# A change to a kernel

A Trainium2 kernel in raw Bass. Each change is traced through the code before it is run; then its result is given, and at the end why.

## The inputs

From the reference program:

~~~python
kernel_name = 'mk_seq_preln_d1_jaxref_r8_078685'
_drawn_inputs = setup_inputs
def setup_inputs(seed: int=0):
    np.random.seed(seed)
    _w = jnp.asarray
    def _L0_attn_setup():
        import jax, jax.numpy as jnp
        import numpy as np
        E = 128
        H = 16
        D = E // H
        WIN = 32
        STRIDE = 128
        G = 1
        B = 2
        L = 4097
        key = jax.random.key(seed)
        ks = jax.random.split(key, 9)
        s = 0.02
        return {'hidden_states': jax.random.normal(ks[0], (B, L, E), jnp.float32), 'Wq': jax.random.normal(ks[1], (E, E), jnp.float32) * s, 'bq': jnp.zeros((E,), jnp.float32), 'Wk': jax.random.normal(ks[2], (E, E), jnp.float32) * s, 'bk': jnp.zeros((E,), jnp.float32), 'Wv': jax.random.normal(ks[3], (E, E), jnp.float32) * s, 'bv': jnp.zeros((E,), jnp.float32), 'Wo': jax.random.normal(ks[4], (E, E), jnp.float32) * s, 'bo': jnp.zeros((E,), jnp.float32)}
    _L0_attn_in = _L0_attn_setup()
    def _L0_ffn_setup():
        import jax, jax.numpy as jnp
        import numpy as np
        NUM_EXPERTS = 8
        TOP_K = 2
        key = jax.random.key(seed)
        ks = jax.random.split(key, 5)
        B, L, E, H, N = (2, 256, 128, 256, NUM_EXPERTS)
        return {'x': jax.random.normal(ks[0], (B, L, E), dtype=jnp.float32), 'gate_kernel': jax.random.normal(ks[1], (E, N), dtype=jnp.float32) / np.sqrt(E), 'w0_kernel': jax.random.normal(ks[2], (N, E, H), dtype=jnp.float32) / np.sqrt(E), 'w1_kernel': jax.random.normal(ks[3], (N, E, H), dtype=jnp.float32) / np.sqrt(E), 'wo_kernel': jax.random.normal(ks[4], (N, H, E), dtype=jnp.float32) / np.sqrt(H)}
    _L0_ffn_in = _L0_ffn_setup()
    _d = {'L0_attn_hidden_states': _L0_attn_in['hidden_states'], 'L0_attn_Wq': _L0_attn_in['Wq'], 'L0_attn_bq': _L0_attn_in['bq'], 'L0_attn_Wk': _L0_attn_in['Wk'], 'L0_attn_bk': _L0_attn_in['bk'], 'L0_attn_Wv': _L0_attn_in['Wv'], 'L0_attn_bv': _L0_attn_in['bv'], 'L0_attn_Wo': _L0_attn_in['Wo'], 'L0_attn_bo': _L0_attn_in['bo'], 'L0_ffn_gate_kernel': _L0_ffn_in['gate_kernel'], 'L0_ffn_w0_kernel': _L0_ffn_in['w0_kernel'], 'L0_ffn_w1_kernel': _L0_ffn_in['w1_kernel'], 'L0_ffn_wo_kernel': _L0_ffn_in['wo_kernel']}
    _x0 = _d['L0_attn_hidden_states']
    _d['L0_attn_hidden_states'] = jax.random.normal(jax.random.fold_in(jax.random.key(seed), 1), (32, 256, 128), dtype=_x0.dtype)
    del _x0
    return _d
def setup_inputs(seed=0):
    import zlib
    import numpy as np
    out = dict(_drawn_inputs(seed))
    spreads = {'L0_attn_bq': (0.0, 0.8),
     'L0_attn_bk': (0.0, 0.8),
     'L0_attn_bv': (0.0, 0.317),
     'L0_attn_bo': (0.0, 0.1)}
    factors = {'L0_attn_Wq': 8.0, 'L0_attn_Wk': 8.0, 'L0_attn_Wv': 3.586}
    for name, (base, spread) in spreads.items():
        noise = np.random.default_rng([zlib.crc32(name.encode()), seed]).standard_normal(out[name].shape)
        drawn = base * np.exp(spread * noise) if base else spread * noise
        out[name] = jnp.asarray(drawn.astype(out[name].dtype))
    for name, factor in factors.items():
        out[name] = (out[name] * factor).astype(out[name].dtype)
    return out
~~~

## The kernel

This version passes the check below. Parts that the changes do not touch are left out, as marked.

~~~python
import concourse.bass as bass
from concourse import mybir
from contextlib import ExitStack
def preln_attention_moe_kernel(
    nc: bass.Bass,
    x: bass.AP,
    wq: bass.AP,
    bq: bass.AP,
    wk: bass.AP,
    bk: bass.AP,
    wv: bass.AP,
    bv: bass.AP,
    wo: bass.AP,
    bo: bass.AP,
    gate: bass.AP,
    w0: bass.AP,
    w1: bass.AP,
    w2: bass.AP,
    out: bass.AP,
):
    fp32 = mybir.dt.float32
    fp32r = mybir.dt.float32r
# ... lines 23 to 25 left out
    ALU = mybir.AluOpType
    ACT = mybir.ActivationFunctionType
    AX = mybir.AxisListType
    NSEQ, SEQ, E = x.shape
    NE, _, H = w0.shape
    HEADS, D, WIN = 16, 8, 32
    SCALE = float(D) ** -0.5
    EPS = 1e-5
    P = 128
    NB = 4
    TOK = NB * P
    NTOK = NSEQ * SEQ
    NT = NTOK // TOK
    NC = NTOK // P
    NS = TOK // SEQ
    HC = H // P
    HG = HEADS // 4
    QC = WIN + 1
    GR = 32
    ROUND = 12582912.0
    NK = NE * (NE - 1) // 2
    SEG = 2 * NK
    XN, X1, WL, WH, NO, ROW = 0, E, 2 * E, 2 * E + 1, 2 * E + 2, 2 * E + 4
    BPC = NC + 1
    CROWS = BPC * P
    DUMMY = NK * BPC
    NROWS = (DUMMY + 1) * P
    MAXB = (NTOK + NK * (P - 1)) // P
    POS = 96
    FULL = NC - (NK - 1)
    RING = 8
    BATCHES = [(2 * i, 2 * i + 1) for i in range(NT // 2 - 1)] + [(NT - 2,), (NT - 1,)]
    MAXC = 2 * NB
    x_v = x.rearrange("s l e -> (s l) e").rearrange("(t j p) e -> t p j e", j=NB, p=P)
    out_rows = out.rearrange("s l e -> (s l) e")
    rows = nc.dram_tensor("class_rows", (NROWS, ROW), fp32).ap()
    ctx = ExitStack()
    with ctx:
        def sb(name, shape, dt=fp32):
            return ctx.enter_context(nc.sbuf_tensor(name, shape, dt))
        def pb(name, shape, dt=fp32):
            return ctx.enter_context(nc.psum_tensor(name, shape, dt))
        def sem(name):
            return ctx.enter_context(nc.semaphore(name))
        ident = sb("ident", [P, P])
        head_mask, head_rows = sb("head_mask", [P, GR]), sb("head_rows", [P, GR])
        in_group, group_rows = sb("in_group", [P, 4]), sb("group_rows", [P, HG])
        bq_group, bk_group = sb("bq_group", [P, 4]), sb("bk_group", [P, HG])
        half_power, eps = sb("half_power", [P, NB]), sb("eps", [P, NB])
        ones_row = sb("ones_row", [1, P])
        ones_b, before_b = sb("ones_b", [P, P], bf16), sb("before_b", [P, P], bf16)
        before = sb("before", [SEG, SEG])
        count_i, count_f = sb("count_i", [P, POS], i32), sb("count_f", [P, POS])
        part_i, part_f = sb("part_i", [P, 1], i32), sb("part_f", [P, 1])
        Wq, Wk, Wv, Wo, WkT = (sb(n, [P, E]) for n in ("Wq", "Wk", "Wv", "Wo", "WkT"))
        Bq, Bk, Bv = (sb(n, [P, 1]) for n in ("Bq", "Bk", "Bv"))
        bias_rows = sb("bias_rows", [2, E])
        has_bias = sb("has_bias", [2, 2, P])
        G = sb("G", [P, NE])
        W_in = sb("W_in", [P, NE, 2 * H])
        W01 = sb("W01", [P, NE, 2, 2 * H], fp32r)
        W2 = sb("W2", [P, NE, HC, E])
        XP = sb("XP", [P, NC, ROW])
        stats1, stats2 = sb("stats1", [P, NB, 6]), sb("stats2", [P, NB, 6])
        mv1, mv2 = sb("mv1", [P, NB, 2]), sb("mv2", [P, NB, 2])
        var1, var2 = sb("var1", [P, NB]), sb("var2", [P, NB])
        rstd1, rstd2 = sb("rstd1", [P, NB]), sb("rstd2", [P, NB])
        mr1, shift1 = sb("mr1", [P, NB]), sb("shift1", [P, NB])
        xn1 = sb("xn1", [P, 2, NB, E])
        xT, xT_win = sb("xT", [P, 2, TOK]), sb("xT_win", [P, NB, 4, WIN])
        q_first = sb("q_first", [P, NS])
        q_glob = sb("q_glob", [P, NS, GR])
        q_heads, k_groups = sb("q_heads", [P, NB, 4, WIN]), sb("k_groups", [P, NB, HG, WIN])
        v_heads = sb("v_heads", [P, 2, NB, E])
        U = sb("U", [P, NS * GR])
        gmax, gshift, gsum, grec = (sb(n, [NS * GR, 1]) for n in ("gmax", "gshift", "gsum", "grec"))
        pg, grec_diag = sb("pg", [NS * GR, SEQ]), sb("grec_diag", [NS * GR, NS * GR])
        pgT = sb("pgT", [P, 2, NS * GR])
        gmix = sb("gmix", [P, NS * GR])
        zmask, zctx = sb("zmask", [P, NS, GR]), sb("zctx", [P, NS])
        wmax = sb("wmax", [P, NB * HG])
        ws, wp, wpT = (sb(n, [P, TOK]) for n in ("ws", "wp", "wpT"))
        den_rec = sb("den_rec", [P, NB * WIN])
        C = sb("C", [P, NB, P])
        x2T = sb("x2T", [P, TOK])
        top, top_no = sb("top", [P, MAXC, 8]), sb("top_no", [P, MAXC, 8], u32)
        top_nof = sb("top_nof", [P, MAXC, 2])
        low, high, tri, cls = (sb(n, [P, MAXC]) for n in ("low", "high", "tri", "cls"))
        turned, gap, signed_gap, tanh_gap = (sb(n, [P, MAXC]) for n in ("turned", "gap", "signed_gap", "tanh_gap"))
        onehot = sb("onehot", [P, MAXC, NK], bf16)
        picked, rank = sb("picked", [P, MAXC, NK]), sb("rank", [P, MAXC])
        base = sb("base", [P, 2, NK])
        dst = sb("dst", [P, NC], u32)
        pad_rows = sb("pad_rows", [P, ROW])
        seg_col = sb("seg_col", [P, 16])
        vals = sb("vals", [P, 4])
        Z = sb("Z", [SEG, 2, POS])
# ... lines 123 to 125 left out
        block_experts = sb("block_experts", [POS, 2], i32)
        xg = sb("xg", [P, RING, ROW])
        x_hi, x_lo = sb("x_hi", [P, 2, P], fp32r), sb("x_lo", [P, 2, P], fp32r)
        sil, hid = sb("sil", [P, 2, 2, H]), sb("hid", [P, 2, 2, H])
        hT = sb("hT", [P, 2, 2 * H])
        y_out = sb("y_out", [P, RING, E])
        F = pb("F", [P, 8, TOK])
        UP = F[:, 0:4]
        x_in = [sem(f"x_in{t}") for t in range(NT)]
        small_in, moe_in = sem("small_in"), sem("moe_in")
        pool_consts, ident_ready, masks_ready, dve_consts = (
            sem(n) for n in ("pool_consts", "ident_ready", "masks_ready", "dve_consts"))
        wkT_done, wkT_ready, bias_done, bias_ready = (sem(n) for n in ("wkT_done", "wkT_ready", "bias_done", "bias_ready"))
        w_hi_ready, w_lo_ready = sem("w_hi_ready"), sem("w_lo_ready")
        (stats1_ready, scale1_ready, xn1_ready, T1_done, xT_ready, QK_done, q_first_ready, qk_ready,
         V_done, v_heads_ready, q_glob_ready, U_done, U_ready) = (
            sem(n) for n in ("stats1_ready", "scale1_ready", "xn1_ready", "T1_done", "xT_ready", "QK_done",
                             "q_first_ready", "qk_ready", "V_done", "v_heads_ready", "q_glob_ready", "U_done", "U_ready"))
        (S_done, G_done, ws_ready, gshift_ready, wp_ready, pg_ready, wpT_ready, diag_ready, PGT_done, pgT_ready,
         CT_done, C_ready, mix_done, gmix_ready, Z_done, zctx_ready, O_done, x1_ready) = (
            sem(n) for n in ("S_done", "G_done", "ws_ready", "gshift_ready", "wp_ready", "pg_ready", "wpT_ready",
                             "diag_ready", "PGT_done", "pgT_ready", "CT_done", "C_ready", "mix_done", "gmix_ready",
                             "Z_done", "zctx_ready", "O_done", "x1_ready"))
        stats2_ready, scale2_ready, xn2_ready, T2_done, x2T_ready, LG_done, top_ready = (
            sem(n) for n in ("stats2_ready", "scale2_ready", "xn2_ready", "T2_done", "x2T_ready", "LG_done", "top_ready"))
        onehot_ready, sgap_ready, tanh_ready, rank_done, dst_ready, base_ready = (
            sem(n) for n in ("onehot_ready", "sgap_ready", "tanh_ready", "rank_done", "dst_ready", "base_ready"))
        scattered, dummy_in, pads_in = sem("scattered"), sem("dummy_in"), sem("pads_in")
        cnt_done, n_ready, cum_done, Z_ready, table_done, table_ready = (
            sem(n) for n in ("cnt_done", "n_ready", "cum_done", "Z_ready", "table_done", "table_ready"))
        xg_in = [sem(f"xg_in{q}") for q in range(RING)]
        stored = [sem(f"stored{q}") for q in range(RING)]
        XT_done, x_hi_ready, x_lo_ready, UP_done, sil_ready, hid_ready, HT_done, hT_ready, Y_done, y_ready = (
            sem(n) for n in ("XT_done", "x_hi_ready", "x_lo_ready", "UP_done", "sil_ready", "hid_ready", "HT_done",
                             "hT_ready", "Y_done", "y_ready"))
        def need(eng, s, n):
            if n > 0:
                eng.wait_ge(s, n)
        def has(t):
            return 0 <= t < NT
        def tile_rows(t, c, n):
            return XP[:, t * NB:(t + 1) * NB, c:c + n]
        def batch_at(s):
            for m, tiles in enumerate(BATCHES):
                if tiles[-1] + 2 == s:
                    return m
            return None
        def chunks_of(m):
            return BATCHES[m][0] * NB, len(BATCHES[m]) * NB
        STEPS = NT + 2
        block = ctx.enter_context(nc.Block())
        @block.sync
        def _(sp):
            def load_x(t):
                sp.dma_start(tile_rows(t, X1, E), x_v[t]).then_inc(x_in[t], 16)
            def load_block(b):
                q = b % RING
                need(sp, stored[q], b // RING * 16)
                if b == FULL:
                    sp.wait_ge(pads_in, NK * 16)
                row = sp.value_load(block_row[b:b + 1, 0:1], min_val=0, max_val=DUMMY * P)
                sp.dma_start(xg[:, q], rows[bass.ds(row, P)]).then_inc(xg_in[q], 16)
            def pad_class(c):
                row = sp.value_load(pad_at[c:c + 1, 0:1], min_val=0, max_val=DUMMY * P)
                sp.dma_start(rows[bass.ds(row, P)], pad_rows[:]).then_inc(pads_in, 16)
            load_x(0)
            for to, src in ((Wq, wq), (Wk, wk), (Wv, wv), (Wo, wo), (G, gate)):
                sp.dma_start(to[:], src).then_inc(small_in, 16)
            for to, src in ((Bq, bq), (Bk, bk), (Bv, bv)):
                sp.dma_start(to[:], src.rearrange("(p o) -> p o", o=1)).then_inc(small_in, 16)
            sp.dma_start(bias_rows[1:2, :], bo.rearrange("(o e) -> o e", o=1)).then_inc(small_in, 16)
            for t in range(1, NT):
                load_x(t)
            sp.wait_ge(pool_consts, 1)
            sp.dma_start(rows[DUMMY * P:(DUMMY + 1) * P], pad_rows[:]).then_inc(dummy_in, 16)
            sp.wait_ge(dummy_in, 16)
            sp.wait_ge(table_ready, 1)
            sp.wait_ge(scattered, NC * 16)
            c = 0
            for b in range(MAXB):
                load_block(b)
                if b >= RING // 2 and c < NK:
                    pad_class(c)
                    pad_class(c + 1)
                    c += 2
            for q in range(RING):
                sp.wait_ge(stored[q], ((MAXB - 1 - q) // RING + 1) * 16)
        @block.gpsimd
        def _(pool):
            g = nc.gpsimd
            def scale1(t):
                pool.wait_ge(stats1_ready, t + 1)
                need(pool, xn1_ready, t)
                g.tensor_tensor(var1[:], mv1[:, :, 1], eps[:], ALU.add)
                pool.drain()
                g.tensor_tensor(rstd1[:], var1[:], half_power[:], ALU.pow)
                pool.drain()
                g.tensor_tensor(mr1[:], mv1[:, :, 0], rstd1[:], ALU.mult)
                pool.drain()
                g.tensor_scalar(shift1[:], mr1[:], -1.0, None, ALU.mult).then_inc(scale1_ready, 1)
            def scale2(t):
                pool.wait_ge(stats2_ready, t + 1)
                need(pool, xn2_ready, t)
                g.tensor_tensor(var2[:], mv2[:, :, 1], eps[:], ALU.add)
                pool.drain()
                g.tensor_tensor(rstd2[:], var2[:], half_power[:], ALU.pow).then_inc(scale2_ready, 1)
            def spread_q_first(t):
                pool.wait_ge(q_first_ready, t + 1)
                need(pool, G_done, t)
                g.tensor_tensor(q_glob[:], q_first[:].unsqueeze(2).broadcast_to([P, NS, GR]),
                                head_mask[:].unsqueeze(1).broadcast_to([P, NS, GR]), ALU.mult).then_inc(q_glob_ready, 1)
            def scatter(m, c):
                pool.wait_ge(dst_ready, m + 1)
                g.indirect_dma_start(rows, bass.IndirectOffsetOnAxis(ap=dst[:, c:c + 1], axis=0), XP[:, c], None,
                                     bounds_check=NROWS - 1, oob_is_err=False).then_inc(scattered, 16)
            def rest_weights(n):
                pool.wait_ge(w_hi_ready, n + 1)
                g.tensor_tensor(W01[:, n, 1], W_in[:, n], W01[:, n, 0], ALU.subtract).then_inc(w_lo_ready, 1)
            def store_block(b):
                q = b % RING
                pool.wait_ge(y_ready, b + 1)
                g.indirect_dma_start(out_rows, bass.IndirectOffsetOnAxis(ap=xg[:, q, NO:NO + 1].bitcast(u32), axis=0),
                                     y_out[:, q], None, bounds_check=NTOK - 1, oob_is_err=False).then_inc(stored[q], 16)
            g.memset(half_power[:], -0.5)
            g.memset(eps[:], EPS)
# ... lines 251 to 274 left out
            g.tensor_tensor(in_group[:], in_group[:], head_mask[:, 8:12], ALU.add)
            pool.drain()
            g.tensor_tensor(in_group[:], in_group[:], head_mask[:, 12:16], ALU.add)
            pool.drain()
            pool.wait_ge(small_in, 9 * 16)
            g.tensor_tensor(bq_group[:], in_group[:], Bq[:].broadcast_to([P, 4]), ALU.mult)
            g.tensor_tensor(bk_group[:], group_rows[:], Bk[:].broadcast_to([P, HG]), ALU.mult).then_inc(masks_ready, 1)
            g.memset(ones_row[:], 1.0)
            g.memset(ones_b[:], 1.0)
            g.memset(before_b[:], 1.0)
            g.memset(before[:], 1.0)
            g.memset(C[:], 0.0)
            g.memset(has_bias[:], 1.0)
            pool.drain()
            g.memset(has_bias[0:1, :, QC:P], 0.0)
            g.memset(has_bias[0:1, 1, 0:1], 0.0)
            g.affine_select(out=before_b[:], in_=before_b[:], compare_op=ALU.is_ge, fill=0.0, base=-1,
                            pattern=[[1, P]], channel_multiplier=-1)
            g.affine_select(out=before[:], in_=before[:], compare_op=ALU.is_ge, fill=0.0, base=-1,
                            pattern=[[1, SEG]], channel_multiplier=-1)
            g.iota(count_i[:], pattern=[[1, POS]], base=0, channel_multiplier=0)
            g.iota(part_i[:], pattern=[[0, 1]], base=0, channel_multiplier=1)
            g.iota(XP[:].bitcast(i32)[:, :, NO], pattern=[[P, NC]], base=0, channel_multiplier=1)
            g.memset(XP[:, :, NO + 1], 0.0)
            g.memset(pad_rows[:], 0.0)
            pool.drain()
            g.memset(pad_rows[:].bitcast(u32)[:, NO:NO + 1], NTOK).then_inc(pool_consts, 1)
            pending = []
            for s in range(STEPS):
# ... lines 304 to 315 left out
                m = batch_at(s)
                if m is not None:
                    c0, n = chunks_of(m)
                    pending += [(m, c) for c in range(c0, c0 + n)]
# ... lines 320 to 324 left out
        def _(act):
            s_ = nc.scalar
            def normalise1(t):
                act.wait_ge(scale1_ready, t + 1)
                need(act, mix_done, t - 1)
                for j in range(NB):
                    last = s_.activation(xn1[:, t % 2, j], XP[:, t * NB + j, X1:X1 + E], ACT.Identity,
                                         scale=rstd1[:, j:j + 1], bias=shift1[:, j:j + 1])
                last.then_inc(xn1_ready, 1)
            def keep_xT(t):
                act.wait_ge(T1_done, t + 1)
                need(act, G_done, t - 1)
                need(act, V_done, t)
                s_.activation(xT[:, t % 2], F[:, 0], ACT.Identity)
                win = F[:, 0].rearrange("p (j q) -> p j q", q=P)[:, :, 1:QC]
                s_.activation(xT_win[:], win.unsqueeze(2).broadcast_to([P, NB, 4, WIN]), ACT.Identity).then_inc(xT_ready, 1)
            def keep_qk(t):
                act.wait_ge(QK_done, t + 1)
                need(act, q_glob_ready, t)
                q = F[:, 0, 0:NB * QC].rearrange("p (j q) -> p j q", q=QC)
                k = F[:, 0, NB * QC:NB * QC + NB * WIN].rearrange("p (j q) -> p j q", q=WIN)
                s_.activation(q_first[:], q[:, 0:NB:2, 0], ACT.Identity, bias=Bq[:, 0:1]).then_inc(q_first_ready, 1)
                need(act, S_done, t)
                for i in range(4):
# ... lines 349 to 354 left out
            def keep_U(t):
                act.wait_ge(U_done, t + 1)
                need(act, G_done, t)
                s_.activation(U[:], F[:, 1, 0:NS * GR], ACT.Identity).then_inc(U_ready, 1)
            def exps(t):
                act.wait_ge(ws_ready, t + 1)
                need(act, wpT_ready, t)
                s_.activation(wp[:], ws[:], ACT.Exp, scale=SCALE).then_inc(wp_ready, 1)
                act.wait_ge(gshift_ready, t + 1)
                need(act, PGT_done, t)
                s_.activation(pg[:], F[0:NS * GR, 3, 0:SEQ], ACT.Exp, scale=SCALE, bias=gshift[:, 0:1],
                              accum_out=gsum[:, 0:1]).then_inc(pg_ready, 1)
            def keep_pgT(t):
                act.wait_ge(PGT_done, t + 1)
                need(act, mix_done, t)
                s_.activation(pgT[:], F[:, 3, SEQ:SEQ + 2 * NS * GR].rearrange("p (c r) -> p c r", c=2),
                              ACT.Identity).then_inc(pgT_ready, 1)
            def keep_mix(t):
                act.wait_ge(mix_done, t + 1)
                need(act, Z_done, t)
                s_.activation(gmix[:], F[:, 5, 0:NS * GR], ACT.Identity).then_inc(gmix_ready, 1)
            def keep_x2T(t):
                act.wait_ge(T2_done, t + 1)
                need(act, LG_done, t)
                s_.activation(x2T[:], F[:, 6], ACT.Identity).then_inc(x2T_ready, 1)
            def tanh(m):
                n = chunks_of(m)[1]
                act.wait_ge(sgap_ready, m + 1)
                s_.activation(tanh_gap[:, 0:n], signed_gap[:, 0:n], ACT.Tanh).then_inc(tanh_ready, 1)
            def keep_base(m):
                act.wait_ge(dst_ready, m + 1)
                s_.activation(base[:], F[:, 7, TOK - NK:TOK].unsqueeze(1).broadcast_to([P, 2, NK]),
                              ACT.Identity).then_inc(base_ready, 1)
            def split_weights(n):
                if n == 0:
                    act.wait_ge(moe_in, 3 * 16)
                s_.activation(W01[:, n, 0], W_in[:, n], ACT.Copy).then_inc(w_hi_ready, 1)
            def silu(b, e):
                act.wait_ge(UP_done, 2 * b + e + 1)
                need(act, hid_ready, 2 * b - 3 + e)
                s_.activation(sil[:, b % 2, e], UP[:, b % 2 * 2 + e, 0:H], ACT.Silu).then_inc(sil_ready, 1)
            def split_x(b):
                act.wait_ge(XT_done, b + 1)
                need(act, UP_done, 2 * (b - 1))
                s_.activation(x_hi[:, b % 2], F[:, 6, 0:P], ACT.Copy).then_inc(x_hi_ready, 1)
            def keep_hT(b):
                act.wait_ge(HT_done, b + 1)
                need(act, Y_done, b - 1)
                s_.activation(hT[:, b % 2], F[:, 4 + b % 2], ACT.Copy).then_inc(hT_ready, 1)
# ... lines 404 to 406 left out
            normalise1(0)
            act.wait_ge(wkT_done, 1)
            s_.activation(WkT[:], F[:, 5, 0:P], ACT.Identity).then_inc(wkT_ready, 1)
            act.wait_ge(bias_done, 1)
            s_.activation(bias_rows[0:1, :], F[0:1, 6, 0:E], ACT.Identity).then_inc(bias_ready, 1)
            act.wait_ge(masks_ready, 1)
            for s in range(STEPS):
# ... lines 414 to 429 left out
                m = batch_at(s)
                if m is not None:
                    tanh(m)
                if has(s + 1):
                    normalise1(s + 1)
                if m is not None:
                    keep_base(m)
            split_x(0)
# ... lines 438 to 446 left out
        def _(dve):
            v = nc.vector
            def statistics(t, stats, mv, ready):
                for j in range(NB):
                    v.bn_stats(stats[:, j], XP[:, t * NB + j, X1:X1 + E])
                dve.drain()
                for j in range(NB):
                    last = v.bn_aggr(mv[:, j], stats[:, j])
                last.then_inc(ready, 1)
            def statistics1(t):
                dve.wait_ge(x_in[t], 16)
                need(dve, scale1_ready, t)
                statistics(t, stats1, mv1, stats1_ready)
            def statistics2(t):
                need(dve, scale2_ready, t)
                dve.drain()
                statistics(t, stats2, mv2, stats2_ready)
            def normalise2(t):
                dve.wait_ge(scale2_ready, t + 1)
                for j in range(NB):
                    last = v.tensor_scalar(XP[:, t * NB + j, XN:XN + E], XP[:, t * NB + j, X1:X1 + E],
                                           mv2[:, j, 0:1], rstd2[:, j:j + 1], ALU.subtract, ALU.mult)
                last.then_inc(xn2_ready, 1)
            def spread_v(t):
                dve.wait_ge(V_done, t + 1)
                need(dve, CT_done, t - 1)
                v.tensor_tensor(v_heads[:, t % 2].rearrange("p w (c r) -> p (w c) r", r=GR),
                                F[:, 1].rearrange("p (w r) -> p w r", r=GR),
                                head_rows[:].unsqueeze(1).broadcast_to([P, NB * HG, GR]), ALU.mult).then_inc(v_heads_ready, 1)
            def window_scores(t):
                dve.wait_ge(S_done, t + 1)
                need(dve, wp_ready, t)
                sc = F[:, 2].rearrange("p (b k) -> p b k", k=WIN)
                v.tensor_reduce(wmax[:], sc, AX.X, ALU.max)
                dve.drain()
                v.tensor_tensor(ws[:].rearrange("p (b k) -> p b k", k=WIN), sc,
                                wmax[:].unsqueeze(2).broadcast_to([P, HG * NB, WIN]), ALU.subtract).then_inc(ws_ready, 1)
            def global_scores(t):
                dve.wait_ge(G_done, t + 1)
                need(dve, pg_ready, t)
                v.tensor_reduce(gmax[:], F[0:NS * GR, 3, 0:SEQ], AX.X, ALU.max)
                dve.drain()
                v.tensor_scalar(gshift[:], gmax[:], -SCALE, None, ALU.mult).then_inc(gshift_ready, 1)
            def turn_probs(t):
                dve.wait_ge(wp_ready, t + 1)
                need(dve, CT_done, t)
                v.transpose(wpT[:], wp[:]).then_inc(wpT_ready, 1)
                dve.wait_ge(pg_ready, t + 1)
                need(dve, PGT_done, t)
                v.reciprocal(grec[:], gsum[:])
                dve.drain()
                n = NS * GR
                v.tensor_scalar(grec_diag[:], ident[0:n, 0:n], grec[:, 0:1], None, ALU.mult).then_inc(diag_ready, 1)
            def window_context(t):
                dve.wait_ge(CT_done, t + 1)
                need(dve, O_done, t)
                n = NB * WIN
                v.reciprocal(den_rec[:], F[:, 4, n:2 * n])
                dve.drain()
                v.tensor_tensor(C[:, :, 1:QC], F[:, 4, 0:n].rearrange("p (w q) -> p w q", q=WIN),
                                den_rec[:].rearrange("p (w q) -> p w q", q=WIN), ALU.mult).then_inc(C_ready, 1)
            def global_context(t):
                dve.wait_ge(Z_done, t + 1)
                n = NS * GR
                v.tensor_tensor(zmask[:], F[:, 5, n:2 * n].rearrange("p (s h) -> p s h", s=NS),
                                head_mask[:].unsqueeze(1).broadcast_to([P, NS, GR]), ALU.mult)
                dve.drain()
                v.tensor_reduce(C[:, 0:NB:2, 0], zmask[:], AX.X, ALU.add).then_inc(zctx_ready, 1)
            def add_attention(t):
                dve.wait_ge(O_done, t + 1)
                dve.wait_ge(xn1_ready, t + 1)
                v.tensor_tensor(tile_rows(t, X1, E), tile_rows(t, X1, E),
                                F[:, 5].rearrange("p (j e) -> p j e", e=E), ALU.add).then_inc(x1_ready, 1)
            def top_two(t, c):
                dve.wait_ge(LG_done, t + 1)
                for j in range(NB):
                    v.max(top[:, c + j], F[:, 6, j * NE:(j + 1) * NE])
                dve.drain()
                for j in range(NB):
                    last = v.max_index(top_no[:, c + j], top[:, c + j], F[:, 6, j * NE:(j + 1) * NE])
                last.then_inc(top_ready, 1)
            def classes(m):
# ... lines 529 to 531 left out
                v.tensor_copy(top_nof[:, 0:n], top_no[:, 0:n, 0:2])
                v.tensor_tensor(gap[:, 0:n], top[:, 0:n, 0], top[:, 0:n, 1], ALU.subtract)
                dve.drain()
                a, b = top_nof[:, 0:n, 0], top_nof[:, 0:n, 1]
# ... lines 536 to 543 left out
                dve.drain()
                v.tensor_tensor(onehot[:, 0:n], count_f[:, 0:NK].unsqueeze(1).broadcast_to([P, n, NK]),
                                cls[:, 0:n].unsqueeze(2).broadcast_to([P, n, NK]), ALU.is_equal).then_inc(onehot_ready, 1)
            def places(m):
                c0, n = chunks_of(m)
                dve.wait_ge(tanh_ready, m + 1)
                v.tensor_scalar(XP[:, c0:c0 + n, WL], tanh_gap[:, 0:n], 0.5, 0.5, ALU.mult, ALU.add)
                v.tensor_scalar(XP[:, c0:c0 + n, WH], tanh_gap[:, 0:n], -0.5, 0.5, ALU.mult, ALU.add)
                dve.wait_ge(rank_done, m + 1)
                v.tensor_tensor(picked[:, 0:n], F[:, 7, 0:n * NK].rearrange("p (j c) -> p j c", c=NK), onehot[:, 0:n], ALU.mult)
                dve.drain()
                v.tensor_reduce(rank[:, 0:n], picked[:, 0:n], AX.X, ALU.add)
                dve.drain()
                v.scalar_tensor_tensor(dst[:, c0:c0 + n], cls[:, 0:n], float(CROWS), rank[:, 0:n], ALU.mult, ALU.add).then_inc(dst_ready, 1)
            (c_cls, c_part, c_full, c_t, c_hi, c_lo, c_65, c_cnt, c_fl, c_rem, c_n, c_blk, c_cum, c_end, c_a, c_b) = (
                seg_col[:, i:i + 1] for i in range(16))
            def segments():
                v.tensor_copy(count_f[:], count_i[:])
                v.tensor_copy(part_f[:], part_i[:])
                dve.drain()
                v.tensor_scalar(c_part, part_f[:], float(NK), None, ALU.is_ge)
                dve.drain()
                v.scalar_tensor_tensor(c_cls, c_part, -float(NK), part_f[:], ALU.mult, ALU.add)
                v.tensor_scalar(c_full, c_part, -1.0, 1.0, ALU.mult, ALU.add)
                v.memset(c_hi, 1.0)
                dve.drain()
                for h in range(2, NE):
                    v.scalar_tensor_tensor(c_t, c_cls, float(h * (h - 1) // 2), c_hi, ALU.is_ge, ALU.add)
                    dve.drain()
                    v.tensor_copy(c_hi, c_t)
                    dve.drain()
                v.scalar_tensor_tensor(c_a, c_hi, -1.0, c_hi, ALU.add, ALU.mult)
                dve.drain()
                v.scalar_tensor_tensor(c_lo, c_a, -0.5, c_cls, ALU.mult, ALU.add)
                v.tensor_scalar(c_65, c_cls, float(BPC), None, ALU.mult)
                v.memset(vals[:, 3:4], 1.0)
                dve.drain()
                v.tensor_copy(vals[:, 1:2], c_lo)
                v.tensor_copy(vals[:, 2:3], c_hi).then_inc(dve_consts, 1)
            def queue():
                r = slice(0, SEG)
                dve.wait_ge(cnt_done, 1)
                v.tensor_copy(c_cnt[r], F[r, 6, 0:1])
                dve.drain()
                v.tensor_scalar(c_a[r], c_cnt[r], 1.0 / P, -(P - 1) / (2.0 * P), ALU.mult, ALU.add)
                dve.drain()
                v.tensor_scalar(c_b[r], c_a[r], ROUND, None, ALU.add)
                dve.drain()
                v.tensor_scalar(c_fl[r], c_b[r], -ROUND, None, ALU.add)
                dve.drain()
                v.scalar_tensor_tensor(c_rem[r], c_fl[r], -float(P), c_cnt[r], ALU.mult, ALU.add)
                v.tensor_tensor(c_t[r], c_fl[r], c_full[r], ALU.mult)
                v.tensor_tensor(c_a[r], c_fl[r], c_part[r], ALU.mult)
                dve.drain()
                v.scalar_tensor_tensor(c_b[r], c_rem[r], 0.0, c_part[r], ALU.is_gt, ALU.mult)
                v.tensor_tensor(c_blk[r], c_a[r], c_65[r], ALU.add)
                dve.drain()
                v.tensor_tensor(c_n[r], c_b[r], c_t[r], ALU.add).then_inc(n_ready, 1)
                v.scalar_tensor_tensor(pad_at[:], c_65[r], float(P), c_cnt[r], ALU.mult, ALU.add)
                dve.wait_ge(cum_done, 1)
                v.tensor_copy(c_cum[r], F[r, 6, 1:2])
                dve.drain()
                v.tensor_tensor(c_end[r], c_cum[r], c_n[r], ALU.add)
                v.tensor_scalar(Z[:, 0], count_f[r, :], c_cum[r], None, ALU.is_ge)
                v.tensor_tensor(c_a[r], c_blk[r], c_cum[r], ALU.subtract)
                dve.drain()
                v.scalar_tensor_tensor(Z[:, 1], count_f[r, :], c_end[r], Z[:, 0], ALU.is_lt, ALU.mult)
                v.tensor_scalar(vals[r, 0:1], c_a[r], -float(DUMMY), None, ALU.add).then_inc(Z_ready, 1)
                dve.wait_ge(table_done, 1)
                v.tensor_copy(table_f[:], F[0:POS, 6, 4:8])
                dve.drain()
                v.scalar_tensor_tensor(c_a[0:POS], table_f[:, 3:4], part_f[0:POS], table_f[:, 0:1], ALU.mult, ALU.add)
                v.tensor_copy(block_experts[:], table_f[:, 1:3])
                dve.drain()
                v.tensor_scalar(block_row[:], c_a[0:POS], float(DUMMY), float(P), ALU.add, ALU.mult).then_inc(table_ready, 1)
            def product(b, e):
                q = b % RING
                if e == 0:
                    dve.wait_ge(xg_in[q], b // RING * 16 + 16)
                dve.wait_ge(sil_ready, 2 * b + e + 1)
                need(dve, HT_done, b - 1)
                v.scalar_tensor_tensor(hid[:, b % 2, e], sil[:, b % 2, e], xg[:, q, WL + e:WL + e + 1],
                                       UP[:, b % 2 * 2 + e, H:2 * H], ALU.mult, ALU.mult).then_inc(hid_ready, 1)
            def rest_x(b):
                dve.wait_ge(x_hi_ready, b + 1)
                v.tensor_tensor(x_lo[:, b % 2], F[:, 6, 0:P], x_hi[:, b % 2], ALU.subtract).then_inc(x_lo_ready, 1)
            def keep_y(b):
                q = b % RING
                dve.wait_ge(Y_done, b + 1)
                v.tensor_tensor(y_out[:, q], xg[:, q, X1:X1 + E], F[:, 7, 0:E], ALU.add).then_inc(y_ready, 1)
            statistics1(0)
            dve.wait_ge(pool_consts, 1)
            segments()
            for s in range(STEPS):
                m = batch_at(s)
                if has(s - 1):
                    window_scores(s - 1)
                    global_scores(s - 1)
                if has(s - 2):
                    normalise2(s - 2)
                if has(s - 1):
                    turn_probs(s - 1)
                if has(s):
                    spread_v(s)
                if has(s - 2):
                    tile = s - 2
                    single = tile >= NT - 2
                    top_two(tile, 0 if single else tile % 2 * NB)
                if has(s - 1):
                    window_context(s - 1)
                if m is not None:
                    classes(m)
                if has(s - 1):
                    global_context(s - 1)
                if has(s + 1):
                    statistics1(s + 1)
                if m is not None:
                    places(m)
                if has(s - 1):
# ... lines 663 to 675 left out
        def _(pe):
            mm = nc.tensor.matmul
            def turn_x1(t):
                pe.wait_ge(xn1_ready, t + 1)
                need(pe, qk_ready, t)
                for j in range(NB):
                    last = nc.tensor.transpose(F[:, 0, j * P:(j + 1) * P], xn1[:, t % 2, j], ident[:])
                last.then_inc(T1_done, 1)
            def project_qk(t):
                pe.wait_ge(xT_ready, t + 1)
                xw = xT[:, t % 2].rearrange("p (j q) -> p j q", q=P)
                nq = NB * QC
                mm(F[:, 0, 0:nq], Wq[:], xw[:, :, 0:QC], start=True, stop=True)
                mm(F[:, 0, nq:nq + NB * WIN], Wk[:], xw[:, :, 1:QC], start=True, stop=True).then_inc(QK_done, 1)
            def project_v(t):
                need(pe, U_ready, t)
                for w in range(NB):
                    last = mm(F[:, 1, w * E:(w + 1) * E], xT_win[:, w].rearrange("p g k -> p (g k)"), Wv[:], start=True, stop=True)
                last.then_inc(V_done, 1)
            def fold_keys(t):
                pe.wait_ge(q_glob_ready, t + 1)
                pe.wait_ge(v_heads_ready, t + 1)
                if t == 0:
                    pe.wait_ge(wkT_ready, 1)
                mm(F[:, 1, 0:NS * GR], WkT[:], q_glob[:].rearrange("p s h -> p (s h)"), start=True, stop=True).then_inc(U_done, 1)
            def score_windows(t):
                pe.wait_ge(qk_ready, t + 1)
                need(pe, ws_ready, t)
                for w in range(NB):
                    last = mm(F[:, 2, w * P:(w + 1) * P], q_heads[:, w].rearrange("p g q -> p (g q)"),
                              k_groups[:, w].rearrange("p c k -> p (c k)"), start=True, stop=True)
                last.then_inc(S_done, 1)
            def score_global(t):
                pe.wait_ge(U_ready, t + 1)
                need(pe, pgT_ready, t)
                mm(F[0:NS * GR, 3, 0:SEQ], q_glob[:].rearrange("p s h -> p (s h)"), Bk[:].broadcast_to([P, SEQ]),
                   start=True, stop=False)
                for b in range(NS):
                    last = mm(F[b * GR:(b + 1) * GR, 3, 0:SEQ], U[:, b * GR:(b + 1) * GR],
                              xT[:, t % 2, b * SEQ:(b + 1) * SEQ], start=False, stop=True)
                last.then_inc(G_done, 1)
            def turn_global_probs(t):
                pe.wait_ge(pg_ready, t + 1)
                pe.wait_ge(diag_ready, t + 1)
                n = NS * GR
                for c in range(SEQ // P):
                    last = mm(F[:, 3, SEQ + c * n:SEQ + (c + 1) * n], pg[:, c * P:(c + 1) * P], grec_diag[:], start=True, stop=True)
                last.then_inc(PGT_done, 1)
            def window_context(t):
                pe.wait_ge(wpT_ready, t + 1)
                need(pe, C_ready, t)
                wt = wpT[:].rearrange("p (w c q) -> p w c q", c=HG, q=WIN)
                for w in range(NB):
                    for c in range(HG):
                        mm(F[32 * c:32 * (c + 1), 4, w * WIN:(w + 1) * WIN], v_heads[:, t % 2, w, 32 * c:32 * (c + 1)],
                           wt[:, w, c], start=True, stop=True)
                n = NB * WIN
                for c in range(HG):
                    last = mm(F[32 * c:32 * (c + 1), 4, n:2 * n], head_rows[:], wt[:, :, c], start=True, stop=True)
                last.then_inc(CT_done, 1)
            def mix_global(t):
                pe.wait_ge(pgT_ready, t + 1)
                need(pe, x1_ready, t)
                for b in range(NS):
                    for c in range(SEQ // P):
                        last = mm(F[:, 5, b * GR:(b + 1) * GR], xn1[:, t % 2, b * 2 + c], pgT[:, c, b * GR:(b + 1) * GR],
                                  start=(c == 0), stop=(c == SEQ // P - 1))
                last.then_inc(mix_done, 1)
            def project_mix(t):
                pe.wait_ge(gmix_ready, t + 1)
                n = NS * GR
                mm(F[:, 5, n:2 * n], Wv[:], gmix[:], start=True, stop=True).then_inc(Z_done, 1)
            def project_out(t):
                pe.wait_ge(C_ready, t + 1)
                pe.wait_ge(zctx_ready, t + 1)
                if t == 0:
                    pe.wait_ge(bias_ready, 1)
                for j in range(NB):
                    mm(F[:, 5, j * E:(j + 1) * E], C[:, j], Wo[:], start=True, stop=False)
                    last = mm(F[:, 5, j * E:(j + 1) * E], has_bias[:, j % 2], bias_rows[:], start=False, stop=True)
                last.then_inc(O_done, 1)
            def turn_x2(t):
                pe.wait_ge(xn2_ready, t + 1)
                need(pe, top_ready, t)
                if t == 0:
                    pe.wait_ge(bias_ready, 1)
                for j in range(NB):
                    last = nc.tensor.transpose(F[:, 6, j * P:(j + 1) * P], XP[:, t * NB + j, XN:XN + E], ident[:])
                last.then_inc(T2_done, 1)
            def score_experts(t):
                pe.wait_ge(x2T_ready, t + 1)
                for j in range(NB):
                    last = mm(F[:, 6, j * NE:(j + 1) * NE], x2T[:, j * P:(j + 1) * P], G[:], start=True, stop=True)
                last.then_inc(LG_done, 1)
            def rank_tokens(m):
# ... lines 771 to 774 left out
                R = F[:, 7, 0:n * NK].rearrange("p (j c) -> p j c", c=NK)
                mm(R, before_b[:], onehot[:, 0:n], start=True, stop=False)
                for d in range(1, n):
                    mm(R[:, d:n], ones_b[:], onehot[:, 0:n - d], start=False, stop=(d == n - 1 and m == 0))
                if m > 0:
                    mm(R, ones_row[:], base[0:1, 0].unsqueeze(1).broadcast_to([1, n, NK]), start=False, stop=True)
                total = F[:, 7, TOK - NK:TOK]
                for j in range(n):
                    last = mm(total, ones_b[:], onehot[:, j], start=(j == 0), stop=(j == n - 1 and m == 0))
                if m > 0:
                    last = mm(total, ones_row[:], base[0:1, 0], start=False, stop=True)
                last.then_inc(rank_done, 1)
            def queue():
                pe.wait_ge(base_ready, len(BATCHES))
                pe.wait_ge(top_ready, NT)
                mm(F[0:SEG, 6, 0:1], base[0:1].rearrange("p r c -> p (r c)"), ones_row[:, 0:1], start=True, stop=True).then_inc(cnt_done, 1)
                pe.wait_ge(n_ready, 1)
                mm(F[0:SEG, 6, 1:2], before[:], seg_col[0:SEG, 10:11], start=True, stop=True).then_inc(cum_done, 1)
                pe.wait_ge(Z_ready, 1)
                mm(F[0:POS, 6, 4:8], Z[:, 1], vals[0:SEG, :], start=True, stop=True).then_inc(table_done, 1)
                pe.wait_ge(table_ready, 1)
                pe.wait_ge(w_lo_ready, NE)
            def turn_x(b):
                q = b % RING
                pe.wait_ge(xg_in[q], b // RING * 16 + 16)
                need(pe, x_lo_ready, b)
                nc.tensor.transpose(F[:, 6, 0:P], xg[:, q, XN:XN + E], ident[:]).then_inc(XT_done, 1)
            def up(b):
# ... lines 803 to 806 left out
                for e in range(2):
                    hi = w01[:, bass.ds(experts[e] * (4 * H), 2 * H)]
                    lo = w01[:, bass.ds(experts[e] * (4 * H) + 2 * H, 2 * H)]
                    to = UP[:, b % 2 * 2 + e]
                    mm(to, x_hi[:, b % 2], hi, start=True, stop=False)
                    mm(to, x_hi[:, b % 2], lo, start=False, stop=False)
                    mm(to, x_lo[:, b % 2], hi, start=False, stop=True).then_inc(UP_done, 1)
                return experts
            def turn_h(b):
                pe.wait_ge(hid_ready, 2 * b + 2)
                need(pe, hT_ready, b - 1)
                for e in range(2):
                    for c in range(HC):
                        i = e * HC + c
                        last = nc.tensor.transpose(F[:, 4 + b % 2, i * P:(i + 1) * P], hid[:, b % 2, e, c * P:(c + 1) * P], ident[:])
                last.then_inc(HT_done, 1)
            def down(b, experts):
                pe.wait_ge(hT_ready, b + 1)
                need(pe, y_ready, b)
                w2_ = W2[:].rearrange("p n c e -> p (n c e)")
                for e in range(2):
                    for c in range(HC):
                        i = e * HC + c
                        last = mm(F[:, 7, 0:E], hT[:, b % 2, i * P:(i + 1) * P],
                                  w2_[:, bass.ds(experts[e] * (HC * E) + c * E, E)],
                                  start=(i == 0), stop=(i == 2 * HC - 1))
                last.then_inc(Y_done, 1)
            pe.wait_ge(ident_ready, 1)
            turn_x1(0)
            pe.wait_ge(small_in, 9 * 16)
            nc.tensor.transpose(F[:, 5, 0:P], Wk[:], ident[:]).then_inc(wkT_done, 1)
            mm(F[0:1, 6, 0:E], Bv[:], Wo[:], start=True, stop=True).then_inc(bias_done, 1)
            pe.wait_ge(pool_consts, 1)
            for s in range(STEPS):
# ... lines 841 to 877 left out
_INS = ['L0_attn_hidden_states', 'L0_attn_Wq', 'L0_attn_bq', 'L0_attn_Wk', 'L0_attn_bk', 'L0_attn_Wv', 'L0_attn_bv',
        'L0_attn_Wo', 'L0_attn_bo', 'L0_ffn_gate_kernel', 'L0_ffn_w0_kernel', 'L0_ffn_w1_kernel', 'L0_ffn_wo_kernel']
def kernel(**inputs):
# ... lines 881 to 886 left out
    for name in _INS:
        a = _np.ascontiguousarray(inputs[name])
        arrays[f"in_{name}_dram"] = a
        args.append(nc.dram_tensor(f"in_{name}_dram", a.shape, _mybir.dt.from_np(a.dtype), kind="ExternalInput").ap())
    shape = tuple(inputs['L0_attn_hidden_states'].shape)
    args.append(nc.dram_tensor("out_0_dram", shape, _mybir.dt.float32, kind="ExternalOutput").ap())
# ... lines 893 to 896 left out
~~~

## The check

Each version is built for the chip and then run in the instruction-level simulator with its race detector on. The run must end, and the outputs must be finite and agree with the reference within bounds. A version can fail by a data race, a semaphore race, a deadlock, NaN or inf, wrong values, a read of memory that it has not written, or a refusal by the build. The simulator fills memory that was never written with NaN and refuses most reads of bytes that still belong to an earlier tile.

## Change 1, to the kernel above

~~~diff
--- before.py
+++ after.py
@@ -80,7 +80,8 @@
         Wq, Wk, Wv, Wo, WkT = (sb(n, [P, E]) for n in ("Wq", "Wk", "Wv", "Wo", "WkT"))
         Bq, Bk, Bv = (sb(n, [P, 1]) for n in ("Bq", "Bk", "Bv"))
         bias_rows = sb("bias_rows", [2, E])
-        has_bias = sb("has_bias", [2, 2, P])
+        bias_left, bias_parts = sb("bias_left", [2, E]), sb("bias_parts", [2, 3, E], bf16)
+        bias6, has_bias = sb("bias6", [6, E], bf16), sb("has_bias", [6, 2, P], bf16)
         G = sb("G", [P, NE])
         W_in = sb("W_in", [P, NE, 2 * H])
         W01 = sb("W01", [P, NE, 2, 2 * H], fp32r)
@@ -98,7 +99,7 @@
         q_heads, k_groups = sb("q_heads", [P, NB, 4, WIN]), sb("k_groups", [P, NB, HG, WIN])
         v_heads = sb("v_heads", [P, 2, NB, E])
         U = sb("U", [P, NS * GR])
-        gmax, gshift, gsum, grec = (sb(n, [NS * GR, 1]) for n in ("gmax", "gshift", "gsum", "grec"))
+        gmax, gtop, gshift, gsum, grec = (sb(n, [NS * GR, 1]) for n in ("gmax", "gtop", "gshift", "gsum", "grec"))
         pg, grec_diag = sb("pg", [NS * GR, SEQ]), sb("grec_diag", [NS * GR, NS * GR])
         pgT = sb("pgT", [P, 2, NS * GR])
         gmix = sb("gmix", [P, NS * GR])
@@ -106,7 +107,7 @@
         wmax = sb("wmax", [P, NB * HG])
         ws, wp, wpT = (sb(n, [P, TOK]) for n in ("ws", "wp", "wpT"))
         den_rec = sb("den_rec", [P, NB * WIN])
-        C = sb("C", [P, NB, P])
+        C = sb("C", [P, NB, QC])
         x2T = sb("x2T", [P, TOK])
         top, top_no = sb("top", [P, MAXC, 8]), sb("top_no", [P, MAXC, 8], u32)
         top_nof = sb("top_nof", [P, MAXC, 2])
@@ -135,7 +136,8 @@
         small_in, moe_in = sem("small_in"), sem("moe_in")
         pool_consts, ident_ready, masks_ready, dve_consts = (
             sem(n) for n in ("pool_consts", "ident_ready", "masks_ready", "dve_consts"))
-        wkT_done, wkT_ready, bias_done, bias_ready = (sem(n) for n in ("wkT_done", "wkT_ready", "bias_done", "bias_ready"))
+        wkT_done, wkT_ready, bias_done, bias_ready, parts_ready, bias_in = (
+            sem(n) for n in ("wkT_done", "wkT_ready", "bias_done", "bias_ready", "parts_ready", "bias_in"))
         w_hi_ready, w_lo_ready = sem("w_hi_ready"), sem("w_lo_ready")
         (stats1_ready, scale1_ready, xn1_ready, T1_done, xT_ready, QK_done, q_first_ready, qk_ready,
          V_done, v_heads_ready, q_glob_ready, U_done, U_ready) = (
@@ -196,6 +198,9 @@
             sp.dma_start(bias_rows[1:2, :], bo.rearrange("(o e) -> o e", o=1)).then_inc(small_in, 16)
             for t in range(1, NT):
                 load_x(t)
+            sp.wait_ge(parts_ready, 1)
+            for i in range(2):
+                sp.dma_start(bias6[3 * i:3 * i + 3], bias_parts[i:i + 1].rearrange("o r e -> o (r e)")).then_inc(bias_in, 16)
             sp.wait_ge(pool_consts, 1)
             sp.dma_start(rows[DUMMY * P:(DUMMY + 1) * P], pad_rows[:]).then_inc(dummy_in, 16)
             sp.wait_ge(dummy_in, 16)
@@ -286,8 +291,8 @@
             g.memset(C[:], 0.0)
             g.memset(has_bias[:], 1.0)
             pool.drain()
-            g.memset(has_bias[0:1, :, QC:P], 0.0)
-            g.memset(has_bias[0:1, 1, 0:1], 0.0)
+            g.memset(has_bias[0:3, :, QC:P], 0.0)
+            g.memset(has_bias[0:3, 1, 0:1], 0.0)
             g.affine_select(out=before_b[:], in_=before_b[:], compare_op=ALU.is_ge, fill=0.0, base=-1,
                             pattern=[[1, P]], channel_multiplier=-1)
             g.affine_select(out=before[:], in_=before[:], compare_op=ALU.is_ge, fill=0.0, base=-1,
@@ -484,9 +489,12 @@
             def global_scores(t):
                 dve.wait_ge(G_done, t + 1)
                 need(dve, pg_ready, t)
+                bias = F[0:NS * GR, 3, SEQ:SEQ + 1]
                 v.tensor_reduce(gmax[:], F[0:NS * GR, 3, 0:SEQ], AX.X, ALU.max)
                 dve.drain()
-                v.tensor_scalar(gshift[:], gmax[:], -SCALE, None, ALU.mult).then_inc(gshift_ready, 1)
+                v.tensor_tensor(gtop[:], gmax[:], bias, ALU.add)
+                dve.drain()
+                v.tensor_scalar(gshift[:], gtop[:], bias, -SCALE, ALU.subtract, ALU.mult).then_inc(gshift_ready, 1)
             def turn_probs(t):
                 dve.wait_ge(wp_ready, t + 1)
                 need(dve, CT_done, t)
@@ -580,6 +588,18 @@
                 dve.drain()
                 v.tensor_copy(vals[:, 1:2], c_lo)
                 v.tensor_copy(vals[:, 2:3], c_hi).then_inc(dve_consts, 1)
+            def split_bias():
+                dve.wait_ge(bias_ready, 1)
+                dve.wait_ge(small_in, 9 * 16)
+                v.tensor_copy(bias_parts[:, 0], bias_rows[:])
+                dve.drain()
+                v.tensor_tensor(bias_left[:], bias_rows[:], bias_parts[:, 0], ALU.subtract)
+                dve.drain()
+                v.tensor_copy(bias_parts[:, 1], bias_left[:])
+                dve.drain()
+                v.tensor_tensor(bias_left[:], bias_left[:], bias_parts[:, 1], ALU.subtract)
+                dve.drain()
+                v.tensor_copy(bias_parts[:, 2], bias_left[:]).then_inc(parts_ready, 1)
             def queue():
                 r = slice(0, SEG)
                 dve.wait_ge(cnt_done, 1)
@@ -634,6 +654,7 @@
             statistics1(0)
             dve.wait_ge(pool_consts, 1)
             segments()
+            split_bias()
             for s in range(STEPS):
                 m = batch_at(s)
                 if has(s - 1):
@@ -708,11 +729,10 @@
             def score_global(t):
                 pe.wait_ge(U_ready, t + 1)
                 need(pe, pgT_ready, t)
-                mm(F[0:NS * GR, 3, 0:SEQ], q_glob[:].rearrange("p s h -> p (s h)"), Bk[:].broadcast_to([P, SEQ]),
-                   start=True, stop=False)
+                mm(F[0:NS * GR, 3, SEQ:SEQ + 1], q_glob[:].rearrange("p s h -> p (s h)"), Bk[:], start=True, stop=True)
                 for b in range(NS):
                     last = mm(F[b * GR:(b + 1) * GR, 3, 0:SEQ], U[:, b * GR:(b + 1) * GR],
-                              xT[:, t % 2, b * SEQ:(b + 1) * SEQ], start=False, stop=True)
+                              xT[:, t % 2, b * SEQ:(b + 1) * SEQ], start=True, stop=True)
                 last.then_inc(G_done, 1)
             def turn_global_probs(t):
                 pe.wait_ge(pg_ready, t + 1)
@@ -749,10 +769,12 @@
                 pe.wait_ge(C_ready, t + 1)
                 pe.wait_ge(zctx_ready, t + 1)
                 if t == 0:
-                    pe.wait_ge(bias_ready, 1)
+                    pe.wait_ge(bias_in, 2 * 16)
+                attn = F[:, 5].rearrange("p (j e) -> p j e", e=E)
+                for r in range(2):
+                    mm(attn[:, r:NB:2], has_bias[:, r], bias6[:].unsqueeze(1).broadcast_to([6, 2, E]), start=(r == 0), stop=False)
                 for j in range(NB):
-                    mm(F[:, 5, j * E:(j + 1) * E], C[:, j], Wo[:], start=True, stop=False)
-                    last = mm(F[:, 5, j * E:(j + 1) * E], has_bias[:, j % 2], bias_rows[:], start=False, stop=True)
+                    last = mm(F[0:QC, 5, j * E:(j + 1) * E], C[:, j], Wo[:], start=False, stop=(j == NB - 1))
                 last.then_inc(O_done, 1)
             def turn_x2(t):
                 pe.wait_ge(xn2_ready, t + 1)
~~~

### Trace

1. The diff, hunk by hunk.
- Allocations: `has_bias` becomes [6,2,128] bf16; `bias_left` [2,128], `bias_parts` [2,3,128] bf16, `bias6` [6,128] bf16 and `gtop` [64,1] are added; `C` shrinks from [128,4,128] to [128,4,33].
- Semaphores `parts_ready` and `bias_in` are added.
- SP: a wait on `parts_ready`, then two DMAs into `bias6` with `bias_in` += 16 each.
- Pool: the zeroed part of `has_bias` widens to rows 0:3.
- DVE `global_scores`: reads bank 3 column 256, uses `gtop`.
- DVE `split_bias`: new, after `segments()`.
- PE `score_global`: the bias goes to column 256, and the score matmuls start their own groups.
- PE `project_out`: waits on `bias_in` instead of `bias_ready`; two bias matmuls fill bank 5, then four 33-row matmuls accumulate.

2. Space. Per partition the additions are 512 + 768 + 256 + 4 bytes, while `has_bias` falls from 1024 to 512 and `C` from 2048 to 528. The net is a reduction of 492 bytes, so allocation is not at issue.

3. Does `split_bias` stall DVE in a cycle? It waits for `bias_ready` ≥ 1 and `small_in` ≥ 144. The loads on `small_in` number 5 + 3 + 1 = 9, so 144 is the full count. `bias_ready` comes from ACT after `normalise1(0)` and the `WkT` copy. Those need `scale1_ready`, hence `stats1_ready`, which `statistics1(0)` raises before `split_bias`, and `wkT_done` and `bias_done`, which PE raises before its loop. The pool's place for `scale1(0)` is in a left-out line, but DVE at s = 0 already waited in `spread_v(0)` for `V_done`. That depends on `xT_win`, which ACT writes in `keep_xT`, after its own `bias_ready` increment. The new wait is therefore implied by one that DVE already met at its next step, and `dve_consts` is incremented before it. No cycle arises.

4. Does SP block anyone? All `load_x(t)` calls are issued first, then `sp.wait_ge(parts_ready, 1)`. The next SP work, the dummy row and the block loads, is not needed by `split_bias`. PE needs `bias_in` = 32 only in `project_out(0)`. This closes.

5. Hazards inside `split_bias`. Row 0 of `bias_rows` is ACT's, covered by `bias_ready`; row 1 is the DMA's, covered by `small_in`. Each dependent pair has `dve.drain()` between it, including the copy that reads `bias_left` before the in-place subtraction. The last copy raises `parts_ready` after the earlier parts were drained. Values: three bf16 pieces of 8 significant bits carry an fp32 value to about 24 bits, so precision stays.

6. The DMA. For i = 0 the source is [1,384] in partition 0 and the destination is `bias6[0:3]`, [3,128]; for i = 1 it is partition 1 to rows 3:6. Are different shapes acceptable? Both sides have 384 bf16 elements, with no cast. The Trainium skill's DMA page takes the engine count from each side's slowest dimension separately and records DMAs with the two sides split differently; here k is 3. The destination steps partitions in dim 0 and the source stays inside one row, so the addressing rules hold. The builder's own shape check is not printed. On `bias_in`, only the full 32 is waited for, so mixed completions of the two DMAs cannot satisfy it early.

7. Masks. Rows 0:3 of `has_bias` pair with the three parts of `Bv·Wo`, rows 3:6 with those of `bo`. Rows 0:3 are zero for columns 33:128 and, in variant 1, for column 0, just as row 0 was. The full memset is drained before the partial ones; those touch disjoint bytes and a later drain precedes `pool_consts`, for which PE waits before its loop.

8. `C`. Pool zeroes it before `pool_consts`. `window_context` writes columns 1:33, `global_context` column 0 of chunks 0 and 2. Column 0 of chunks 1 and 3 remains the memset's zero. Rows 33..127 of the attention output formerly got zero from `C`; now they get only the bias. Every byte of `C[:, j]`, [128,33], has a writer.

9. Bank 5 written bits. The r = 0 matmul (`start=True`) writes chunks 0 and 2 on 128 partitions and clears the bank's bits in all four quadrants first. Does r = 1 with `start=False` add to stale data? Its columns 128:256 and 384:512 have clear bits, so it overwrites; the Trainium skill's PSUM page names this idiom, with disjoint columns. Then j = 0..3 add on partitions 0:33 where all bits are set. Partitions 33..63 of quadrant 1 are not outputs and keep the bias. `stop` falls only on j = 3; the flag has no effect on the chip by the same page. `add_attention` reads [128,512], all of it written. Operands are bf16 with bf16 and fp32 with fp32, N = 256 and 128.

10. Bank 5 ordering. The r = 0 matmul overwrites columns 0:64 and 64:128's neighbours while earlier readers might remain. `keep_mix` finished before `project_mix` through `gmix_ready`, and `global_context` raises `zctx_ready` after its last PSUM read; both precede. After the step, `mix_global(t+1)` needs `x1_ready`.

11. The removed `bias_ready` wait in `project_out`. It protected `bias_rows`, which PE no longer reads. ACT's read of bank 6 is still protected by `bias_ready` in `turn_x2(0)`; ACT's read of bank 5 by `wkT_ready` in `fold_keys(0)`. PE reads `bias6` only after `bias_in`.

12. Bank 3. The bias lands at [0:64, 256], and the score groups b = 0, 1 use `start=True` on quadrants 0 and 1. That clears bits, not data, so column 256 survives for DVE. Who overwrites it? `turn_global_probs(t)` writes columns 256:384 after `pg_ready`, which follows `gshift_ready`, raised by DVE's last read. In the next trip `score_global(t+1)` rewrites it after `pgT_ready` ≥ t + 1, so `keep_pgT(t)` is finished. For t = 0 no reader precedes. `G_done` on the last matmul covers the earlier ones, because matmuls complete in order.

13. `global_scores` operands. The `tensor_tensor` has one SBUF and one PSUM input; the `tensor_scalar` has a PSUM pointer scalar and an immediate, and the Trainium skill's PSUM page does not count pointer scalars. `gtop` has drains on both sides. Values: gshift = -SCALE·((gmax + bias) - bias), which is -SCALE·gmax up to rounding. `pg` now lacks the bias q·bk, but it is one number per row, so softmax is unchanged; a rounding slip in the shift cancels between `pg` and `gsum`.

14. Weighing. Buffers, bits, counts and orders close, and the left-out `keep_qk`, `classes` and `rank_tokens` lines touch nothing changed. The riskiest new access is the r = 1 bias matmul without `start`, closed by `start=(r == 0)` clearing the whole of bank 5 just before it. The unequal DMA shapes leave some doubt about the build. The forecast is that the version passes.

Verdict before the run: it passes the check (chance of passing: 87 in 100).

### Result

The version was refused by the build.

~~~text
RuntimeError: Attempt to read from psum tensor F but that data is in the middle of an accumulation group. 
~~~

## Trying a fix

The message says that F was read while a group in it was still open; it names no bank. In `project_out`, the `has_bias` matmuls write all 128 partitions of bank 5, open with `start=(r == 0)` and carry `stop=False`. The only stop is on j = 3, which writes `F[0:QC, 5, 384:512]`, 33 partitions and one chunk. Partitions 64 to 127 never receive a stop, yet `add_attention` reads all 128 after `O_done`. The old loop closed each chunk on 128 partitions. The repair must close everything that the bias opened, without putting a 33-row product before its bias. Moving the bias last would add onto old data in rows 33 to 63. One last matmul over the whole bank, with the zero `before_b[0, 0]` as moving value, closes it. The groups of `score_global` all stop on their own outputs.

~~~diff
--- before.py
+++ after.py
@@ -775,6 +775,6 @@
                     mm(attn[:, r:NB:2], has_bias[:, r], bias6[:].unsqueeze(1).broadcast_to([6, 2, E]), start=(r == 0), stop=False)
                 for j in range(NB):
-                    last = mm(F[0:QC, 5, j * E:(j + 1) * E], C[:, j], Wo[:], start=False, stop=(j == NB - 1))
-                last.then_inc(O_done, 1)
+                    mm(F[0:QC, 5, j * E:(j + 1) * E], C[:, j], Wo[:], start=False, stop=False)
+                mm(F[:, 5], ones_b[0:1], before_b[0:1, 0:1].broadcast_to([1, TOK]), start=False, stop=True).then_inc(O_done, 1)
             def turn_x2(t):
                 pe.wait_ge(xn2_ready, t + 1)
~~~

The closing matmul covers 128 partitions and 512 columns, so its stop reaches every output of the group before `O_done`. All written bits are set by then, so it adds 1 times 0 and leaves the values. `before_b` is finished before `pool_consts`, for which PE waits before its loop, and the operands are both bf16 with one row. No buffer or count is added. What remains is the broadcast operand and a later fault that the refusal may have hidden. Chance of passing: 84 in 100.

The patched version passed the check.

The run confirms that stopping bank 5 on all partitions and columns lets the kernel pass; the patched version was not run on a chip. The closing matmul alone does not show which extent is needed, partitions or columns, since it covers both. The patch keeps every part of the change and adds one zero-valued matmul of 512 columns per tile. That matmul leaves the values as they were and the stop flag has no effect on the chip, so the patch only satisfies the check's rule; it does not mend a fault that a chip would meet.

## Why change 1 failed

For matmuls like these, this check wants a PSUM group stopped before it is read: that rule comes from the message. In this change the only stopping matmul wrote 33 partitions and the last chunk's 128 columns, so partitions 64 to 127 never received a stop, while `add_attention` reads 128 partitions and 512 columns. Stopping the whole of what is read was enough. Before the change, each of the four chunks ended with a matmul over all 128 rows carrying `stop=True`, so nothing was open when `add_attention` read. The Trainium skill's PSUM page gives the stop flag no effect in hardware, so only the check objects.

On a chip. The build refuses this version, so no program exists and nothing reaches a chip.

The trace in hindsight. Step 9 is where it went wrong, in what it left out: "`stop` falls only on j = 3; the flag has no effect on the chip by the same page." It answered a question about the hardware bits and assumed that the check ignores the flag as well. It had already noted that partitions 33..63 are not outputs of the `C[:, j]` matmuls; one line more would have compared the stop's partitions and columns with those that `add_attention` reads. Step 14 then put the remaining build doubt on the DMA shapes; the patched version keeps both DMAs and passes.

Step 10 describes the first bias matmul's columns badly: r = 0 covers 0:128 and 256:384, not 0:64 with "64:128's neighbours". The ordering it claims stands.

To carry over. When a stop is moved, dropped or narrowed, compare, bank by bank, the partitions that the stopping matmuls write with those that the next PSUM read covers. A page saying the stop flag does nothing in hardware does not settle what the check refuses.
